# A change to a kernel

A Trainium2 kernel in raw Bass. Each change is traced through the code before it is run; then its result is given, and at the end why.

## The inputs

From the reference program:

~~~python
kernel_name = 'mk_conv_attn_hybrid_d2_conv_nhwc256_r4_64897f'
~~~

The reference program's inputs, by name, type and shape:

~~~text
x: float32 [8, 16, 16, 64]
L0_conv_dw_w: float32 [3, 3, 1, 64]
L0_conv_dw_b: float32 [64]
L0_conv_om_w: float32 [64, 216]
L0_conv_om_b: float32 [216]
L0_conv_vp_w: float32 [64, 64]
L0_conv_vp_b: float32 [64]
L0_conv_op_w: float32 [64, 64]
L1_attn_Wq: float32 [64, 64]
L1_attn_bq: float32 [64]
L1_attn_Wk: float32 [64, 64]
L1_attn_bk: float32 [64]
L1_attn_Wv: float32 [64, 64]
L1_attn_bv: float32 [64]
L1_ffn_gate_w: float32 [64, 16]
L1_ffn_gate_b: float32 [16]
L1_ffn_w1: float32 [16, 64, 128]
L1_ffn_w2: float32 [16, 64, 128]
L1_ffn_w3: float32 [16, 128, 64]
~~~

## The kernel

This version passes the check below. Parts that the changes do not touch are left out, as marked.

~~~python
from contextlib import ExitStack
import concourse.bass as bass
from concourse import mybir
F32 = mybir.dt.float32
F32R = mybir.dt.float32r
BF16 = mybir.dt.bfloat16
I32 = mybir.dt.int32
U32 = mybir.dt.uint32
ALU = mybir.AluOpType
ACT = mybir.ActivationFunctionType
AX_X = mybir.AxisListType.X
P = 128
IMAGES, H, W, C = 8, 16, 16, 64
PIX = H * W
TT = IMAGES * PIX // P
TPI = PIX // P
GROUPS = 8
GC = C // GROUPS
TAPS = 9
OFFSETS = 2 * TAPS
OMJ = 3 * TAPS
DUO = 2
DUOS = GROUPS // DUO
QUADS = 4
SLABS = IMAGES // 2
SELS = 9
ROWS = 120
BANK = 512
PAIRS = (TAPS + 1) // 2
BATCHES = TAPS
WPI = 2 * BATCHES
TRING, PROD, LAG = 3, 4, 1
EXPERTS, HIDDEN = 16, 128
SCALE = float(C) ** -0.5
GN_EPS, LN_EPS = 1e-5, 1e-5
COUPLES = IMAGES // 2
CAP = IMAGES * PIX
DEAD = EXPERTS * CAP
ROW = C + 2
STEPS = (2 * CAP - EXPERTS) // P + EXPERTS
BLANK = 16 * ROW
BLANKS = 9
def positive(value):
    return not isinstance(value, int) or value > 0
def count(eng, value):
    return value if isinstance(value, int) else eng.snap(value)
def spread(ap, dim, n):
    ap = ap.unsqueeze(dim)
    return ap.broadcast_to([n if k == dim else size for k, size in enumerate(ap.shape)])
KEEP = {"pair": P, "fold": 2 * 32, "rows": DUO, "vp_w": 2 * C, "vp_bias": 2 * DUO * GC, "op_w": C, "dw": TAPS,
        "dw_bias": 1, "om_b": QUADS, "kernel_at": QUADS}
START = {"om_w": QUADS * P, "sel": SELS * P, "grid": QUADS * PIX}
KEEP_COLS, START_COLS = sum(KEEP.values()), sum(START.values())
def columns(pack):
    ends, end = [], 0
    for width in pack.values():
        ends.append(slice(end, end + width))
        end += width
    return ends
def conv_stage(nc, d, t_tok, pack, pack_in, slots, blank_in):
    with ExitStack() as ctx:
        def sb(name, shape, dt=F32, where=ctx):
            return where.enter_context(nc.sbuf_tensor(name, shape, dt))
        def sem(name):
            return ctx.enter_context(nc.semaphore(name))
# ... lines 66 to 110 left out
        ps_t = [ctx.enter_context(nc.psum_tensor(f"ps_t{i}", [P, 2, BANK], F32)) for i in range(TRING)]
        ps_d = ctx.enter_context(nc.psum_tensor("ps_d", [P, BANK], F32))
        ps_m = ctx.enter_context(nc.psum_tensor("ps_m", [P, BANK], F32))
# ... lines 114 to 152 left out
        Y, X, M = 0, 1, 2
        REPS = [(Y, 0), (M, 0), (Y, 1), (M, 1), (X, 0), (Y, 2), (M, 2), (Y, 3), (M, 3), (Y, 4), (M, 4),
                (X, 1), (X, 2), (X, 3)]
        JOBS = [("om", 0), ("om", 1), ("v", 0)] + [("rep", r) for r in range(len(REPS))]
        JOBS.insert(2 * LAG + 1, ("out", 0))
        RESIDUAL_AT = 2 * LAG + 1
        TAPS_AT = (4, 5, 7, 8, 10, 11, 13, 14, 16)
        XV_AT = 6
        FIRST = [(Y, 0), (M, 0), (X, 0), (Y, 1), (M, 1), (X, 1), (Y, 2),
                 (M, 2), (X, 2), (Y, 3), (M, 3), (X, 3), (M, 4), (Y, 4)]
        BY_ACT = [job for job in FIRST if job[0] == Y or job == (X, 3)]
        BY_DVE = [job for job in FIRST if job not in BY_ACT]
        TURNED = 2
        FIRST_B = PAIRS - TURNED
        def first_bank(r):
            return ps_m[:, :] if r % 7 == 6 else ps_t[r % 7 // 2][:, r % 7 % 2, :]
        def outs(n, r):
            return len(REPS) * n + r - len(BY_DVE)
        def pair_taps(k):
            return slice(2 * k, min(2 * k + 2, TAPS))
        def product(w, par):
            return prod[(WPI * par + w) % PROD]
        block = ctx.enter_context(nc.Block())
        @block.sync
        def _(sp):
            sp.dma_start(x_turned[:, :, :, :].rearrange("p s y x -> p (s y x)"), d["x_turned"]).then_inc(x_in, 16)
            sp.dma_start(keep[:, :], d["keep"]).then_inc(keep_in, 16)
            sp.dma_start(start[:, :], d["start"]).then_inc(start_in, 16)
            sp.dma_start(t_tok[:, :, :], xview).then_inc(tokens_in, 16)
            sp.dma_start(pack[:, :], d["attention"]).then_inc(pack_in, 16)
            def blank_slots(first, last):
                view = slots[0:DEAD, :].rearrange("(p r) c -> p (r c)", p=P).rearrange("p (j a b) -> p j a b", a=2, b=BLANK)
                for j in range(first, last):
                    sp.dma_start(view[:, j, :, :], spread(blank[:, :], 1, 2)).then_inc(blank_in, 16)
            def fill(n, par):
                used = count(sp, WPI * (n - 1))
                if positive(used):
                    sp.wait_ge(weighted, used)
                for k in range(PAIRS):
                    sp.wait_ge(a_done, PAIRS * n + k + 1)
                    for m in range(DUOS):
                        src = a[32 * m:32 * m + 32, pair_taps(k), :]
                        sp.dma_start(a_rep[par][:, m, pair_taps(k), :],
                                     src.unsqueeze(1).broadcast_to([32, 4, src.shape[1], PIX]))\
                          .then_inc(a_filled[k][m // 2], 16)
            sp.wait_ge(blanked, 1)
            blank_slots(0, 3)
            fill(0, 0)
            blank_slots(3, 5)
            fill(1, 1)
            blank_slots(5, 8)
            sp.dma_start(slots[DEAD:DEAD + P, :], blank[:, 0:ROW]).then_inc(blank_in, 16)
            with sp.Fori(1, IMAGES // 2) as it:
                for par in range(2):
                    fill(2 * it + par, par)
# ... lines 208 to 227 left out
            def values(n, slab):
                if positive(n):
                    pe.wait_ge(om_copied, 2 * n + 2)
                pe.wait_ge(xv_ready, slab + 1)
                for y in range(H):
                    for m in range(DUOS):
                        mm = pe.matmul(ps_m[32 * m:32 * m + 32, 32 * y:32 * y + 32],
                                       xv[:, y, :, :].rearrange("p r x -> p (r x)"),
                                       vp_w[:, :, 16 * m:16 * m + 16], start=True, stop=True)
                mm.then_inc(v_ps, 1)
            def output(i, free_sem, free):
                pe.wait_ge(d_copied, i + 1)
                pe.wait_ge(free_sem, free)
                for t in range(TPI):
                    for h in range(2):
                        mm = pe.matmul(ps_m[:, t * C:(t + 1) * C],
                                       d_sb[:, h * PIX + t * P:h * PIX + (t + 1) * P], op_w,
                                       start=h == 0, stop=h == 1)
                mm.then_inc(out_ps, 1)
            def spread_out(kind, k, bank):
                if k < PAIRS - 1:
                    parts = [(k, 2 * kind), (k, 2 * kind + 1)]
                else:
                    parts = [(0, 6), (1, 7)] if kind == Y else [(2, 8)]
                for s, (q, which) in enumerate(parts):
                    mm = pe.matmul(bank[:, s * PIX:(s + 1) * PIX], sel[:, which, :], om_r[:, q, :],
                                   start=True, stop=True)
                mm.then_inc(rep_ps, 1)
# ... lines 256 to 271 left out
            def replicate(r, n, free_sem, free):
                kind, k = REPS[r]
                pe.wait_ge(free_sem, free)
                if r in (0, 5):
                    pe.wait_ge(om_low, 2 * n + (1 if r == 0 else 2))
                spread_out(kind, k, ps_m[:, :])
            def emptied(t):
                for r in (7 + 2 * t, 8 + 2 * t):
                    if FIRST[r] in BY_ACT:
                        pe.wait_ge(rep_out, BY_ACT.index(FIRST[r]) + 1)
                    else:
                        pe.wait_ge(first_out, BY_DVE.index(FIRST[r]) + 1)
# ... lines 284 to 329 left out
            def freed(s, n):
                kind, r = JOBS[s]
                if kind == "om":
                    return om_copied, 2 * n + r + 1
                return rep_out, outs(n, r + 1)
            def ahead_of(s, n, slab, par, out):
                kind, r = JOBS[s - 1]
                if kind == "out":
                    return (t_done, n - 1) if out else ahead_of(s - 1, n, slab, par, out)
                if kind == "v":
                    return (v_done, slab + 1) if par else ahead_of(s - 1, n, slab, par, out)
                return freed(s - 1, n)
# ... lines 342 to 396 left out
            def values_in(s):
                act.wait_ge(xn_ready, s + 1)
                if positive(s):
                    act.wait_ge(v_ps, s)
                act.activation(xv[:, :, :, :], spread(inner(s), 2, DUO), ACT.Copy).then_inc(xv_ready, 1)
            def copy_offsets(half, n):
                act.wait_ge(om_ps, 2 * n + half + 1)
                if positive(2 * n + half - 1):
                    act.wait_ge(om_low, 2 * n + half - 1)
                bank = ps_m[:, :] if positive(n) else ps_t[0][:, half, :]
                for q in range(2):
                    op = act.activation(om_f[0:ROWS, 2 * half + q, :], bank[0:ROWS, q * PIX:(q + 1) * PIX],
                                        ACT.Identity, bias=om_bias[0:ROWS, 2 * half + q:2 * half + q + 1])
                op.then_inc(om_copied, 1)
            def high_offsets(half, n):
                act.wait_ge(om_copied, 2 * n + half + 1)
                if positive(len(REPS) * n):
                    act.wait_ge(rep_ps, len(REPS) * n)
                act.activation(om_r[0:ROWS, 2 * half:2 * half + 2, :], om_f[0:ROWS, 2 * half:2 * half + 2, :],
                               ACT.Copy).then_inc(om_high, 1)
# ... lines 417 to 438 left out
            def hat(r, n, par):
                kind, k = REPS[r]
                act.wait_ge(rep_out, outs(n, r + 1))
                for dst, done in ((a, a_hat), (b[par], b_done))[kind:(2 if k == PAIRS - 1 else kind + 1)]:
                    v = dst[:, pair_taps(k), :]
                    act.activation(v, v, ACT.Relu, bias=1.0, scale=-1.0).then_inc(done, 1)
            def copy_d(i):
                act.wait_ge(reduced, BATCHES * (i + 1))
                if positive(i):
                    act.wait_ge(out_ps, i)
                act.activation(d_sb[:, :], ps_d[:, :], ACT.Copy).then_inc(d_copied, 1)
# ... lines 450 to 470 left out
            def reps(n, npar, slab):
                for r, (kind, k) in enumerate(REPS):
                    copy_rep(r, n, npar)
                    if r and REPS[r - 1][0] != M:
                        hat(r - 1, n, npar)
                    if r == XV_AT and slab is not None:
                        values_in(slab)
                hat(len(REPS) - 1, n, npar)
# ... lines 479 to 552 left out
            def v_out(slab):
                dve.wait_ge(v_ps, slab + 1)
                if positive(2 * slab):
                    dve.wait_ge(vt_ready, 2 * slab)
                dve.tensor_tensor(v_sb[:, :, :, :, :].rearrange("p y h j c -> p y (h j c)"),
                                  ps_m[:, :].rearrange("p (y c) -> p y c", y=H),
                                  spread(vp_bias, 1, H), ALU.add).then_inc(v_done, 1)
# ... lines 560 to 576 left out
            def residual(i):
                if isinstance(i, int) and i == 0:
                    dve.wait_ge(tokens_in, 16)
                dve.wait_ge(out_ps, i + 1)
                t = t_tok[:, bass.ds(TPI * i, TPI), :].rearrange("p t c -> p (t c)")
                dve.tensor_tensor(t, ps_m[:, 0:TPI * C], t, ALU.add).then_inc(t_done, 1)
            def image(i, par, slab, at_slab, made):
                for w in range(WPI):
                    weight(w, i, par)
                    if par and made and w == 2:
                        v_out(at_slab)
                    if w == RESIDUAL_AT and not (isinstance(i, int) and i == 0):
                        residual(i - 1)
                    if slab is not None and w in TAPS_AT:
                        tap_step(TAPS_AT.index(w), slab)
# ... lines 592 to 594 left out
            def first_out_mask(k):
                dve.wait_ge(rep_ps, FIRST.index((M, k)) + 1)
                if k > 1:
                    dve.wait_ge(a_done, k - 1)
                wide = 2 if k < PAIRS - 1 else 1
                sign = -1.0 if k < TURNED else 1.0
                dve.tensor_scalar(mask[k % 2][:, 0:wide, :].rearrange("p t x -> p (t x)"),
                                  first_bank(FIRST.index((M, k)))[:, 0:wide * PIX], sign, None, ALU.mult)\
                   .then_inc(first_out, 1)
            def first_abs(k):
                dve.wait_ge(rep_ps, FIRST.index((X, k)) + 1)
                dve.tensor_scalar(b[0][:, pair_taps(k), :].rearrange("p t x -> p (t x)").bitcast(I32),
                                  first_bank(FIRST.index((X, k))).bitcast(I32), 0x7FFFFFFF, None, ALU.bitwise_and)\
                   .then_inc(first_out, 1)
            def first_turn(k):
                dve.wait_ge(first_out, BY_DVE.index((X, k)) + 1)
                v = b[0][:, pair_taps(k), :]
                dve.tensor_scalar(v, v, 1.0, 1.0, ALU.min, ALU.subtract).then_inc(first_hat, 1)
            for k in range(PAIRS):
                first_out_mask(k)
                if (X, k) in BY_DVE:
                    first_abs(k)
                if k < TURNED:
                    first_turn(k)
            image(0, 0, 1, None, True)
            image(1, 1, None, 1, True)
            with dve.Fori(1, IMAGES // 2 - 1) as it:
                image(2 * it, 0, it + 1, None, True)
                image(2 * it + 1, 1, None, it + 1, True)
            image(IMAGES - 2, 0, None, None, True)
            image(IMAGES - 1, 1, None, None, False)
            residual(IMAGES - 1)
        @block.gpsimd
        def _(pool):
            pool.memset(minus_half[:, :], -0.5).then_inc(zeroed, 1)
            pool.memset(xpad[:, :, :, :], 0.0).then_inc(zeroed, 1)
            pool.memset(blank[:, :], 1.0).then_inc(blanked, 1)
            pool.wait_ge(zeroed, 2)
            pool.wait_ge(gn_steps, 5)
            pool.tensor_tensor(grstd[:, :], gvar_eps[:, :], minus_half[:, :], ALU.pow).then_inc(gn_pow, 1)
            def low_offsets(half, n):
                if half == 0 and positive(n):
                    pool.wait_ge(a_done, PAIRS * n)
                pool.wait_ge(om_high, 2 * n + half + 1)
                q = slice(2 * half, 2 * half + 2)
                pool.tensor_tensor(om_r[64:ROWS, q, :], om_f[64:ROWS, q, :], om_r[64:ROWS, q, :].bitcast(F32),
                                   ALU.subtract).then_inc(om_low, 1)
            def tables(n, par, slab):
                pool.wait_ge(keep_in, 16)
                pool.wait_ge(om_low, 2 * n + 2)
                pool.wait_ge(v_done, slab + 1)
                if positive(WPI * (n - 1)):
                    pool.wait_ge(sampled, WPI * (n - 1))
                for j in range(DUO):
                    op = pool.tensor_tensor(vt[par][:, :, j, :, :].rearrange("p h y c -> p y h c"),
                                            v_sb[:, :, par, j, :].rearrange("p y (h c) -> p y h c", h=2),
                                            spread(spread(spread(rows[:, j], 1, H), 2, 2), 3, 4), ALU.mult)
                op.then_inc(vt_ready, 1)
            def masked(k, n, par):
                pool.wait_ge(a_hat, PAIRS * n + k + 1)
                if isinstance(n, int) and n == 0:
                    pool.wait_ge(first_out, BY_DVE.index((M, k)) + 1)
                v = a[:, pair_taps(k), :]
                wide = 2 if k < PAIRS - 1 else 1
                pool.tensor_tensor(v, v, mask[(PAIRS * par + k) % 2][:, 0:wide, :], ALU.mult).then_inc(a_done, 1)
            def image(n, par, slab):
                low_offsets(0, n)
                low_offsets(1, n)
                tables(n, par, slab)
                for k in range(PAIRS):
                    masked(k, n, par)
            image(0, 0, 0)
            image(1, 1, 0)
            image(2, 0, 1)
            with pool.Fori(1, IMAGES // 2 - 1) as it:
                image(2 * it + 1, 1, it)
                image(2 * it + 2, 0, it + 1)
            image(IMAGES - 1, 1, SLABS - 1)
ATTENTION = {"q_w": P, "k_w": P, "v_w": P, "v_bias": P, "gate_w": 2 * EXPERTS, "gate_bias": EXPERTS, "ident": P,
             "ones": P, "before": P, "q_bias": 1, "k_bias": 1, "expert_row": EXPERTS, "expert_at": EXPERTS,
             "step_at": 1, "step_row": 1}
ATTENTION_COLS = sum(ATTENTION.values())
def token_stage(nc, d, out, t_tok, pack, pack_in, rows, parts, blank_in):
    K = 2 * TPI
    RING, WRING = 12, 6
    LOADS = 4
    CHUNKS = 2 * COUPLES
    HALF = K // 2
    LN_STEPS = 2 * K + 1
    GATE_STEPS = 2 * K + 3
    with ExitStack() as ctx:
        def sb(name, shape, dt=F32):
            return ctx.enter_context(nc.sbuf_tensor(name, shape, dt))
        def ps(name):
            return ctx.enter_context(nc.psum_tensor(name, [P, 2, BANK], F32))
        def sem(name):
            return ctx.enter_context(nc.semaphore(name))
        two = range(2)
        at = {n: pack[:, cols] for n, cols in zip(ATTENTION, columns(ATTENTION))}
        ident, ones, q_bias, k_bias = at["ident"], at["ones"], at["q_bias"], at["k_bias"]
        minus_half = sb("minus_half2", [P, K])
        stats = [sb(f"ln_stats{s}", [P, K, 6]) for s in two]
        moments = [sb(f"ln_moments{s}", [P, COUPLES, K, 2]) for s in two]
        var_eps = [sb(f"ln_var{s}", [P, COUPLES, K]) for s in two]
        rstd = [sb(f"ln_rstd{s}", [P, COUPLES, K]) for s in two]
        normed = [sb(f"ln_out{s}", [P, TPI, 2, C]) for s in two]
        xt = [sb(f"xt{s}", [P, TPI * P]) for s in two]
        q_s = sb("q_s", [P, PIX])
        k_s = sb("k_s", [P, PIX])
        v_sb = [sb(f"v_tok{b}", [P, TPI, 2, C + 1]) for b in two]
        top = sb("score_max", [P, K])
        ntop = sb("score_nmax", [P, K])
        prob = sb("prob", [P, 2, TPI, PIX])
        prob_t = sb("prob_t", [P, 2, TPI, PIX])
        rsum = sb("prob_rsum", [P, K])
        logit = sb("logit", [P, K, EXPERTS])
        top8 = sb("top8", [P, K, 8])
        idx8 = sb("idx8", [P, K, 8], U32)
        gap = sb("gap", [P, K])
        gap_exp = sb("gap_exp", [P, K])
        gap_sum = sb("gap_sum", [P, K])
        chosen = sb("chosen", [P, K, 2])
        hot = sb("hot", [P, K, 2, EXPERTS])
        hots = sb("hots", [P, K, EXPERTS])
        tally = sb("tally", [P, COUPLES, EXPERTS])
        pick = sb("pick", [P, K, 2, EXPERTS])
        slot_f = sb("slot_f", [P, K, 2])
        slot_at = sb("slot_at", [P, TT, 2], I32)
        stage = sb("stage", [P, TT, 2, ROW])
        full = sb("full", [P, EXPERTS], I32)
        tiles = sb("tiles", [P, EXPERTS], I32)
        flat = sb("flat", [P, EXPERTS])
        ends = sb("ends", [P, EXPERTS])
        skip = sb("skip", [P, EXPERTS])
        past = sb("past", [P, EXPERTS])
        skipped = sb("skipped", [P, EXPERTS])
        sums = sb("sums", [P, 2])
        cols = sb("cols", [P, 2])
        table = sb("table", [2, P], I32)
        x_in = [sb(f"x_in{b}", [P, C + ROW]) for b in range(RING)]
        w_in = [sb(f"w_in{b}", [P, HIDDEN + C]) for b in range(WRING)]
        xs = [sb(f"xs{b}", [P, P]) for b in two]
        gated = [sb(f"gated{b}", [P, P]) for b in two]
        hidden = [sb(f"hidden{b}", [P, P]) for b in two]
        y_sb = [sb(f"y_sb{b}", [P, C]) for b in range(RING)]
        both = [sb(f"both{b}", [P, HALF, 2, C]) for b in range(CHUNKS)]
        added = [sb(f"added{b}", [P, HALF, C]) for b in range(CHUNKS)]
        bank_xv, bank_s, bank_p, bank_go = ps("ps_xv"), ps("ps_s"), ps("ps_p"), ps("ps_go")
        ps_x = [bank_xv[:, 0, 0:PIX], bank_go[:, 0, 0:PIX]]
        ps_qk = bank_xv[:, 0, :].rearrange("p (w x) -> p w x", w=2)
        ps_v = bank_xv[:, 1, 0:2 * P]
        ps_c = bank_xv[:, 1, 0:EXPERTS]
        ps_tab = bank_xv[0:2, 1, P:2 * P]
        ps_s = bank_s[:, :, :].rearrange("p i (t x) -> p i t x", t=TPI)
        ps_p = bank_p[:, :, :].rearrange("p i (k x) -> p i k x", k=TPI)
        ps_g = bank_go[:, 0, 0:K * EXPERTS]
        ps_r = bank_go[:, 0, K * EXPERTS:2 * K * EXPERTS]
        ps_o = bank_go[:, 1, 0:K * (C + 1)].rearrange("p (k c) -> p k c", k=K)
        ps_xt = [bank_xv[:, b, 0:P] for b in two]
        ps_h1 = [bank_s[:, b, 0:P] for b in two]
        ps_h2 = [bank_p[:, b, 0:P] for b in two]
        ps_y = [bank_go[:, b, 0:C] for b in two]
        cleared = sem("cleared2")
        ln_stat = [sem(f"ln_stat{s}") for s in two]
        ln_pow = [sem(f"ln_pow{s}") for s in two]
        ln_done = [sem(f"ln_done{s}") for s in two]
        x_ps = [sem(f"x_ps{s}") for s in two]
        x_done = [sem(f"x_done{s}") for s in two]
        qk_ps = sem("qk_ps")
        v_ps = sem("v_ps2")
        q_done = sem("q_done")
        k_done = sem("k_done")
        v_done = sem("v_done2")
        s_ps = sem("s_ps")
        max_step = sem("max_step")
        exp_done = sem("exp_done")
        p_ps = sem("p_ps")
        p_done = sem("p_done")
        o_ps = sem("o_ps")
        rsum_done = sem("rsum_done")
        res_done = sem("res_done")
        g_ps = sem("g_ps")
        g_step = sem("g_step")
        gap_done = sem("gap_done")
        gap_expd = sem("gap_expd")
        hots_done = sem("hots_done")
        tallied = sem("tallied")
        r_ps = sem("r_ps")
        pick_step = sem("pick_step")
        slot_step = sem("slot_step")
        slot_done = sem("slot_done")
        share_step = sem("share_step")
        share_done = sem("share_done")
        staged = sem("staged")
        placed = sem("placed")
        c_ps = sem("c_ps")
        tab_step = sem("tab_step")
        cols_done = sem("cols_done")
        tab_ps = sem("tab_ps")
        tab_done = sem("tab_done")
        x_here = [sem(f"x_here{b}") for b in range(RING)]
        w_here = [sem(f"w_here{b}") for b in range(WRING)]
        sent = [sem(f"sent{b}") for b in range(RING)]
        xt_ps = sem("xt_ps")
        xs_done = sem("xs_done")
        h_ps = sem("h_ps")
        silu_done = sem("silu_done")
        hidden_done = sem("hidden_done")
        y_ps = sem("y_ps")
        y_done = sem("y_done")
        both_in = [sem(f"both_in{b}") for b in range(CHUNKS)]
        sum_done = sem("sum_done")
        finished = sem("finished")
        stored = sem("stored")
        out_view = out.rearrange("n h w c -> (n h w) c").rearrange("(t p) c -> p t c", p=P)
        parts_view = parts.rearrange("(t p w) c -> p t w c", p=P, w=2)
        w_rows = d["experts"]
        def table_values(eng, line, s, most):
            ahead = min(LOADS, STEPS - s)
            return nc.values_load_multi_w_load_instructions(
                table[line:line + 1, s:s + ahead], engines=(eng.engine,), min_val=0, max_val=most,
                skip_runtime_bounds_check_because="the table's entries are clamped where they are made")[1]
        def uses(s):
            return s // RING + 1
        block = ctx.enter_context(nc.Block())
        @block.sync
        def _(sp):
            sp.wait_ge(tab_done, 1)
            sp.wait_ge(placed, 16 * 2 * TT)
            for s in range(STEPS):
                b = s % RING
                if s % LOADS == 0:
                    at_rows = table_values(sp, 0, s, DEAD)
                row = at_rows[s % LOADS]
                if positive(s - RING + 1):
                    sp.wait_ge(sent[b], 16 * (uses(s) - 1))
                sp.dma_start(x_in[b][:, 0:C], rows[bass.ds(row, P), 0:C]).then_inc(x_here[b], 16)
                sp.dma_start(x_in[b][:, C:C + ROW], rows[bass.ds(row, P), :]).then_inc(x_here[b], 16)
            for b in range(RING):
                sp.wait_ge(sent[b], 16 * ((STEPS - 1 - b) // RING + 1))
            for c in range(0, CHUNKS, 2):
                sp.dma_start(both[c][:, :, :, :], parts_view[:, HALF * c:HALF * (c + 1), :, :]).then_inc(both_in[c], 16)
            for c in range(0, CHUNKS, 2):
                sp.wait_ge(finished, c + 1)
                sp.dma_start(out_view[:, HALF * c:HALF * (c + 1), :], t_tok[:, HALF * c:HALF * (c + 1), :])\
                  .then_inc(stored, 16)
            sp.wait_ge(stored, 16 * CHUNKS)
        @block.vector
        def _(dve):
            def ln_stats(s, q):
                if s:
                    dve.wait_ge(res_done, q + 1)
                for k in range(K):
                    dve.bn_stats(stats[s][:, k, :], t_tok[:, K * q + k, :]).then_inc(ln_stat[s], 1)
            def ln_moments(s, q):
                dve.wait_ge(ln_stat[s], LN_STEPS * q + K)
                for k in range(K):
                    dve.bn_aggr(moments[s][:, q, k, :], stats[s][:, k, :]).then_inc(ln_stat[s], 1)
            def ln_variance(s, q):
                dve.wait_ge(ln_stat[s], LN_STEPS * q + 2 * K)
                dve.tensor_scalar(var_eps[s][:, q, :], moments[s][:, q, :, 1], LN_EPS, None, ALU.add)\
                   .then_inc(ln_stat[s], 1)
            def ln_apply(s, q):
                dve.wait_ge(ln_pow[s], q + 1)
                if positive(q):
                    dve.wait_ge(x_ps[s], q)
                    if s:
                        dve.wait_ge(staged, 2 * q)
                for k in range(K):
                    i, t = divmod(k, TPI)
                    op = dve.tensor_scalar(normed[s][:, t, i, :], t_tok[:, K * q + k, :], moments[s][:, q, k, 0:1],
                                           rstd[s][:, q, k:k + 1], ALU.subtract, ALU.mult)
                op.then_inc(ln_done[s], 1)
            def score_max(q):
                dve.wait_ge(s_ps, q + 1)
                dve.tensor_reduce(top[:, :], bank_s[:, :, :].rearrange("p i (t x) -> p (i t) x", t=TPI), AX_X, ALU.max)\
                   .then_inc(max_step, 1)
            def score_negate(q):
                dve.wait_ge(max_step, 2 * q + 1)
                if positive(q):
                    dve.wait_ge(exp_done, K * q)
                dve.tensor_scalar(ntop[:, :], top[:, :], -SCALE, None, ALU.mult).then_inc(max_step, 1)
            def invert_sums(q):
                dve.wait_ge(o_ps, q + 1)
                dve.reciprocal(rsum[:, :], ps_o[:, :, C]).then_inc(rsum_done, 1)
            def add_values(q):
                dve.wait_ge(rsum_done, q + 1)
                for k in range(K):
                    tokens = t_tok[:, K * q + k, :]
                    op = dve.scalar_tensor_tensor(out=tokens, in0=ps_o[:, k, 0:C], scalar=rsum[:, k:k + 1], in1=tokens,
                                                  op0=ALU.mult, op1=ALU.add)
                op.then_inc(res_done, 1)
            def gate_logits(q):
                dve.wait_ge(g_ps, q + 1)
                dve.tensor_tensor(logit[:, :, :].rearrange("p (i t) e -> p i t e", i=2),
                                  ps_g.rearrange("p (t i e) -> p i t e", t=TPI, i=2),
                                  spread(spread(at["gate_bias"], 1, TPI), 1, 2), ALU.add).then_inc(g_step, 1)
            def top_largest(q):
                dve.wait_ge(g_step, GATE_STEPS * q + 1)
                for k in range(K):
                    dve.max(top8[:, k, :], logit[:, k, :]).then_inc(g_step, 1)
            def top_index(q):
                dve.wait_ge(g_step, GATE_STEPS * q + 1 + K)
                if positive(q):
                    dve.wait_ge(gap_expd, q)
                dve.tensor_tensor(gap[:, :], top8[:, :, 1], top8[:, :, 0], ALU.subtract).then_inc(gap_done, 1)
                for k in range(K):
                    dve.max_index(idx8[:, k, :], top8[:, k, :], logit[:, k, :]).then_inc(g_step, 1)
            def top_hot(q):
                dve.wait_ge(g_step, GATE_STEPS * q + 1 + 2 * K)
# ... lines 905 to 915 left out
            def top_slot(q):
                dve.wait_ge(r_ps, q + 1)
                dve.tensor_tensor(pick[:, :, :, :], hot[:, :, :, :],
                                  spread(ps_r.rearrange("p (k e) -> p k e", k=K), 2, 2), ALU.mult).then_inc(pick_step, 1)
                dve.wait_ge(pick_step, q + 1)
                dve.tensor_reduce(slot_f[:, :, :], pick[:, :, :, :], AX_X, ALU.add).then_inc(slot_step, 1)
                dve.wait_ge(slot_step, q + 1)
                dve.tensor_copy(slot_at[:, K * q:K * (q + 1), :], slot_f[:, :, :]).then_inc(slot_done, 1)
            def top_share(q):
                dve.wait_ge(gap_expd, q + 1)
                dve.tensor_scalar(gap_sum[:, :], gap_exp[:, :], 1.0, None, ALU.add).then_inc(share_step, 1)
                dve.wait_ge(share_step, 2 * q + 1)
                first = stage[:, K * q:K * (q + 1), 0, C]
                dve.reciprocal(first, gap_sum[:, :]).then_inc(share_step, 1)
                dve.wait_ge(share_step, 2 * q + 2)
                dve.tensor_tensor(stage[:, K * q:K * (q + 1), 1, C], gap_exp[:, :], first, ALU.mult)\
                   .then_inc(share_done, 1)
# ... lines 933 to 957 left out
            def keep_x(s):
                dve.wait_ge(xt_ps, s + 1)
                if positive(s - 1):
                    dve.wait_ge(h_ps, s - 1)
                dve.tensor_copy(xs[s % 2][:, :], ps_xt[s % 2]).then_inc(xs_done, 1)
            def hide(s):
                dve.wait_ge(silu_done, s + 1)
                if positive(s - 1):
                    dve.wait_ge(y_ps, s - 1)
                dve.tensor_tensor(hidden[s % 2][:, :], ps_h2[s % 2], gated[s % 2][:, :], ALU.mult).then_inc(hidden_done, 1)
            def finish(q):
                dve.wait_ge(both_in[q], 16)
                dve.tensor_tensor(added[q][:, :, :], both[q][:, :, 0, :], both[q][:, :, 1, :], ALU.add).then_inc(sum_done, 1)
                dve.wait_ge(sum_done, q + 1)
                tokens = t_tok[:, HALF * q:HALF * (q + 1), :]
                dve.tensor_tensor(tokens, added[q][:, :, :], tokens, ALU.add).then_inc(finished, 1)
            def ln(s, q):
                ln_stats(s, q)
                ln_moments(s, q)
                ln_variance(s, q)
            def largest(q):
                score_max(q)
                score_negate(q)
            def residual(q):
                invert_sums(q)
                add_values(q)
            def choose(q):
                gate_logits(q)
                top_largest(q)
                top_index(q)
                top_hot(q)
            def place(q):
                top_slot(q)
                top_share(q)
            dve.wait_ge(pack_in, 16)
            ln(0, 0)
            ln(0, 1)
            ln_apply(0, 0)
            ln(0, 2)
            ln_apply(0, 1)
            ln(0, 3)
            largest(0)
            ln_apply(0, 2)
            residual(0)
            ln(1, 0)
            largest(1)
            ln_apply(1, 0)
            ln_apply(0, 3)
            choose(0)
            residual(1)
            ln(1, 1)
            largest(2)
            ln_apply(1, 1)
            place(0)
            choose(1)
            residual(2)
            ln(1, 2)
            largest(3)
            ln_apply(1, 2)
            place(1)
            choose(2)
            residual(3)
            ln(1, 3)
            place(2)
            ln_apply(1, 3)
            choose(3)
            place(3)
            step_table()
            keep_x(0)
            keep_x(1)
            hide(0)
            for s in range(STEPS):
                if s + 2 < STEPS:
                    keep_x(s + 2)
                if s + 1 < STEPS:
                    hide(s + 1)
            for c in range(CHUNKS):
                finish(c)
        @block.gpsimd
        def _(pool):
            pool.memset(minus_half[:, :], -0.5).then_inc(cleared, 1)
            for b in two:
                pool.memset(v_sb[b][:, :, :, C:C + 1], 1.0).then_inc(cleared, 1)
            pool.iota(stage[:, :, :, C + 1:C + 2].bitcast(I32), [[2 * P, TT], [1, 2]], base=0, channel_multiplier=2)\
                .then_inc(cleared, 1)
            pool.wait_ge(cleared, 4)
            def power(s, q):
                pool.wait_ge(ln_stat[s], LN_STEPS * (q + 1))
                pool.tensor_tensor(rstd[s][:, q, :], var_eps[s][:, q, :], minus_half[:, :], ALU.pow)\
                    .then_inc(ln_pow[s], 1)
            def place(q, half):
                pool.wait_ge(staged, 2 * (q + 1))
                pool.wait_ge(blank_in, 16 * BLANKS)
                pool.wait_ge(slot_done, q + 1)
                pool.wait_ge(share_done, q + 1)
                for k in range(K * q + HALF * half, K * q + HALF * (half + 1)):
                    for w in two:
                        pool.indirect_dma_start(
                            out=rows[:, :], out_offset=bass.IndirectOffsetOnAxis(ap=slot_at[:, k, w:w + 1], axis=0),
                            in_=stage[:, k, w, :], in_offset=None)\
                            .then_inc(placed, 16)
            def send(s):
                b = s % RING
                pool.wait_ge(y_done, s + 1)
                pool.indirect_dma_start(
                    out=parts[:, :],
                    out_offset=bass.IndirectOffsetOnAxis(ap=x_in[b][:, C + ROW - 1:C + ROW].bitcast(I32), axis=0),
                    in_=y_sb[b][:, :], in_offset=None, bounds_check=last_part, oob_is_err=False)\
                    .then_inc(sent[b], 16)
            for q in range(COUPLES):
                power(0, q)
            power(1, 0)
            power(1, 1)
            place(0, 0)
            power(1, 2)
            place(0, 1)
            place(1, 0)
            power(1, 3)
            place(1, 1)
            for q in (2, 3):
                for half in two:
                    place(q, half)
            last_part = pool.snap(2 * TT * P - 1)
            for s in range(STEPS):
                send(s)
        @block.scalar
        def _(act):
            act.wait_ge(pack_in, 16)
            def turned(s, q):
                act.wait_ge(x_ps[s], q + 1)
                if positive(q):
                    act.wait_ge(g_ps if s else v_ps, q)
                act.activation(xt[s][:, :], ps_x[s], ACT.Copy).then_inc(x_done[s], 1)
            def copy_qk(q):
                act.wait_ge(qk_ps, q + 1)
                if positive(q):
                    act.wait_ge(s_ps, q)
                act.activation(q_s[:, :], ps_qk[:, 0, :], ACT.Identity, bias=q_bias).then_inc(q_done, 1)
                act.activation(k_s[:, :], ps_qk[:, 1, :], ACT.Identity, bias=k_bias).then_inc(k_done, 1)
            def copy_v(q):
                act.wait_ge(v_ps, q + 1)
                act.wait_ge(cleared, 4)
                if positive(q - 1):
                    act.wait_ge(o_ps, q - 1)
                act.activation(v_sb[q % 2][:, :, :, 0:C], ps_v.rearrange("p (t i c) -> p t i c", t=TPI, i=2), ACT.Copy)\
                   .then_inc(v_done, 1)
            def exps(q, i):
                act.wait_ge(max_step, 2 * q + 2)
                if positive(q):
                    act.wait_ge(p_ps, 2 * q)
                for t in range(TPI):
                    k = TPI * i + t
                    act.activation(prob[:, i, t, :], ps_s[:, i, t, :], ACT.Exp, bias=ntop[:, k:k + 1], scale=SCALE)\
                       .then_inc(exp_done, 1)
            def copy_p(q, i):
                act.wait_ge(p_ps, 2 * q + i + 1)
                if positive(q):
                    act.wait_ge(o_ps, q)
                act.activation(prob_t[:, i, :, :], ps_p[:, i, :, :], ACT.Copy).then_inc(p_done, 1)
            def keep(q):
                act.wait_ge(ln_done[1], q + 1)
                for i in two:
                    k = K * q + TPI * i
                    act.activation(stage[:, k:k + TPI, :, 0:C], spread(normed[1][:, :, i, :], 2, 2), ACT.Copy)\
                       .then_inc(staged, 1)
            def gap_exps(q):
                act.wait_ge(gap_done, q + 1)
                if positive(q):
                    act.wait_ge(share_done, q)
                act.activation(gap_exp[:, :], gap[:, :], ACT.Exp).then_inc(gap_expd, 1)
            expert_rows = []
            def weights_in(s):
                b = s % WRING
                if s == 0:
                    act.wait_ge(tab_done, 1)
                if s % LOADS == 0:
                    expert_rows.extend(table_values(act, 1, s, (EXPERTS - 1) * P))
                if positive(s - WRING + 1):
                    act.wait_ge(y_ps, s - WRING + 1)
                act.dma_start(w_in[b][:, :], w_rows[bass.ds(expert_rows[s], P), :]).then_inc(w_here[b], 16)
            def silu(s):
                act.wait_ge(h_ps, s + 1)
                if positive(s - 1):
                    act.wait_ge(hidden_done, s - 1)
                act.activation(gated[s % 2][:, :], ps_h1[s % 2], ACT.Silu).then_inc(silu_done, 1)
            def shared(s):
                b = s % RING
                act.wait_ge(y_ps, s + 1)
                if positive(s - RING + 1):
                    act.wait_ge(sent[b], 16 * (uses(s) - 1))
                act.activation(y_sb[b][:, :], ps_y[s % 2], ACT.Copy, scale=x_in[b][:, C + ROW - 2:C + ROW - 1])\
                   .then_inc(y_done, 1)
            def weights(q):
                exps(q, 0)
                exps(q, 1)
            def turned_weights(q):
                copy_p(q, 0)
                copy_p(q, 1)
# ... lines 1156 to 1201 left out
                act.wait_ge(finished, c + 1)
                act.dma_start(out_view[:, HALF * c:HALF * (c + 1), :], t_tok[:, HALF * c:HALF * (c + 1), :])\
                   .then_inc(stored, 16)
        @block.tensor
        def _(pe):
            pe.wait_ge(pack_in, 16)
            def turn(s, q):
                pe.wait_ge(ln_done[s], q + 1)
                if positive(q):
                    pe.wait_ge(pick_step if s else k_done, q)
                for t in range(TPI):
                    mm = pe.transpose(ps_x[s][:, t * P:(t + 1) * P],
                                      normed[s][:, t, :, :].rearrange("p i c -> p (i c)"), ident)
                mm.then_inc(x_ps[s], 1)
            def project_qk(q):
                pe.wait_ge(x_done[0], q + 1)
                for c, n in enumerate(("q_w", "k_w")):
                    mm = pe.matmul(ps_qk[:, c, :], at[n], xt[0][:, :], start=True, stop=True)
                mm.then_inc(qk_ps, 1)
            def project_v(q):
                if positive(q):
                    pe.wait_ge(v_done, q)
                for t in range(TPI):
                    pe.matmul(ps_v[:, t * P:(t + 1) * P], xt[0][:, t * P:(t + 1) * P], at["v_w"], start=True, stop=False)
                    mm = pe.matmul(ps_v[:, t * P:(t + 1) * P], ones, at["v_bias"], start=False, stop=True)
                mm.then_inc(v_ps, 1)
            def scores(q):
                pe.wait_ge(q_done, q + 1)
                pe.wait_ge(k_done, q + 1)
                if positive(q):
                    pe.wait_ge(exp_done, K * q)
                for t in range(TPI):
                    for i in two:
                        h = slice(64 * i, 64 * i + 64)
                        mm = pe.matmul(ps_s[:, i, t, :], q_s[h, t * P:(t + 1) * P], k_s[h, :], start=True, stop=True)
                mm.then_inc(s_ps, 1)
            def turn_p(q):
                for i in two:
                    pe.wait_ge(exp_done, K * q + TPI * (i + 1))
                    if positive(2 * (q - 1) + i + 1):
                        pe.wait_ge(p_done, 2 * (q - 1) + i + 1)
                    for t in range(TPI):
                        for k in range(TPI):
                            mm = pe.transpose(ps_p[:, i, k, t * P:(t + 1) * P], prob[:, i, t, k * P:(k + 1) * P], ident)
                    mm.then_inc(p_ps, 1)
            def values(q):
                pe.wait_ge(v_done, q + 1)
                if positive(q):
                    pe.wait_ge(res_done, q)
                for i in two:
                    pe.wait_ge(p_done, 2 * q + i + 1)
                    for t in range(TPI):
                        for k in range(TPI):
                            mm = pe.matmul(ps_o[:, TPI * i + t, :], prob_t[:, i, k, t * P:(t + 1) * P],
                                           v_sb[q % 2][:, k, i, :], start=k == 0, stop=k == TPI - 1)
                mm.then_inc(o_ps, 1)
            def gate_product(q):
                pe.wait_ge(x_done[1], q + 1)
                for t in range(TPI):
                    mm = pe.matmul(ps_g[:, 2 * EXPERTS * t:2 * EXPERTS * (t + 1)], xt[1][:, t * P:(t + 1) * P],
                                   at["gate_w"], start=True, stop=True)
                mm.then_inc(g_ps, 1)
            def rank(q):
                pe.wait_ge(hots_done, q + 1)
                pe.matmul(ps_r, at["before"], hots[:, :, :].rearrange("p k e -> p (k e)"), start=True, stop=False)
                for k in range(K - 1):
                    pe.matmul(ps_r[:, EXPERTS * (k + 1):], ones, spread(hots[:, k, :], 1, K - 1 - k),
                              start=False, stop=False)
                if positive(q):
                    pe.wait_ge(tallied, q)
                for c in range(q):
                    pe.matmul(ps_r, ones, spread(tally[:, c, :], 1, K), start=False, stop=False)
                pe.matmul(ps_r, ones, spread(at["expert_row"], 1, K), start=False, stop=True).then_inc(r_ps, 1)
            def counts():
                pe.wait_ge(tallied, COUPLES)
                pe.wait_ge(v_done, COUPLES)
                for c in range(COUPLES):
                    mm = pe.matmul(ps_c, ones, tally[:, c, :], start=c == 0, stop=c == COUPLES - 1)
                mm.then_inc(c_ps, 1)
                pe.wait_ge(cols_done, 2)
                pe.matmul(ps_tab, cols[:, :], ident, start=True, stop=True).then_inc(tab_ps, 1)
            def turn_in(s):
                b = s % RING
                pe.wait_ge(x_here[b], 32 * uses(s))
                if positive(s - 1):
                    pe.wait_ge(xs_done, s - 1)
                pe.transpose(ps_xt[s % 2], x_in[b][:, 0:2 * C], ident).then_inc(xt_ps, 1)
            def products(s):
                b = s % WRING
                pe.wait_ge(xs_done, s + 1)
                pe.wait_ge(w_here[b], 16 * (s // WRING + 1))
                if positive(s - 1):
                    pe.wait_ge(hidden_done, s - 1)
                pe.matmul(ps_h1[s % 2], w_in[b][0:C, 0:HIDDEN], xs[s % 2][0:C, :], start=True, stop=True)
                pe.matmul(ps_h2[s % 2], w_in[b][C:P, 0:HIDDEN], xs[s % 2][C:P, :], start=True, stop=True)\
                  .then_inc(h_ps, 1)
            def output(s):
                b = s % WRING
                pe.wait_ge(hidden_done, s + 1)
                if positive(s - 1):
                    pe.wait_ge(y_done, s - 1)
                pe.matmul(ps_y[s % 2], hidden[s % 2][:, :], w_in[b][:, HIDDEN:HIDDEN + C], start=True, stop=True)\
                  .then_inc(y_ps, 1)
            turn(0, 0)
            project_qk(0)
            project_v(0)
            scores(0)
            turn(0, 1)
            project_qk(1)
            turn_p(0)
            values(0)
            scores(1)
            project_v(1)
            turn(0, 2)
            project_qk(2)
            turn(1, 0)
            project_v(2)
            turn_p(1)
            gate_product(0)
            values(1)
            scores(2)
            rank(0)
            turn(0, 3)
            project_qk(3)
            project_v(3)
            turn(1, 1)
            turn_p(2)
            gate_product(1)
            values(2)
            scores(3)
            rank(1)
            turn(1, 2)
            turn_p(3)
            gate_product(2)
            values(3)
            rank(2)
            turn(1, 3)
            gate_product(3)
            rank(3)
            counts()
            turn_in(0)
            turn_in(1)
            products(0)
            for s in range(STEPS):
                if s + 2 < STEPS:
                    turn_in(s + 2)
                if s + 1 < STEPS:
                    products(s + 1)
                output(s)
def shape_arrays(np):
    ident = np.eye(P, dtype=np.float32)
    pair = np.zeros((P, P), np.float32)
    for r in range(P):
        pair[r, r] = pair[r, r ^ 1] = 0.5
    fold = np.zeros((P, 2, 32), np.float32)
    for r in range(P):
        for h in range(2):
            fold[r, h, GC * h + 4 * (r // 64) + r % 4] = 1.0
    rows = (np.arange(P)[:, None] // 16 % DUO == np.arange(DUO)).astype(np.float32)
    sel = np.zeros((P, SELS, P), np.float32)
    at = np.arange(P)
    for which in range(SELS):
        for part in (0, 64):
            sel[part + 8 * min(which, 6) + at // 16, which, at] = 1.0
        if which in (0, 1, 6):
            sel[ROWS, which], sel[ROWS + 1, which] = -(at % 16), 1.0
        if which in (2, 3, 7):
            sel[ROWS, which], sel[ROWS + 2, which] = -(at % 16), 1.0
    grid = np.zeros((P, QUADS, H, W), np.float32)
    grid[ROWS] = 1.0
    grid[ROWS + 1] = np.arange(H)[:, None]
    grid[ROWS + 2] = np.arange(W)[None, :]
    kernel_at = np.zeros((P, QUADS), np.float32)
    for q in range(QUADS):
        for r, (tap, kind) in enumerate(places(q)):
            step = (tap % 3 - 1, tap // 3 - 1, 0)[kind]
            for part in (0, 64):
                kernel_at[part + 8 * r:part + 8 * r + 8, q] = step
    first = np.zeros((P, 1), np.float32)
    first[0] = 1.0
    expert_at = np.arange(EXPERTS, dtype=np.float32)[None, :]
    step_at = at.astype(np.float32).reshape(P, 1)
    return {"ident": ident, "pair": pair, "ones": np.ones((P, P), np.float32),
            "before": (at[:, None] < at[None, :]).astype(np.float32), "expert_row": first * expert_at * CAP,
            "expert_at": np.repeat(expert_at, P, 0), "step_at": step_at, "step_row": step_at * P,
            "fold": fold.reshape(P, -1), "rows": rows, "sel": sel.reshape(P, -1),
            "grid": grid.reshape(P, -1), "kernel_at": kernel_at}
def places(q):
    y, x, m = 1, 0, 2
    rows = [(2 * q, y), (2 * q + 1, y), (2 * q, x), (2 * q + 1, x), (2 * q, m), (2 * q + 1, m)]
    return rows + ([(TAPS - 1, (y, x, m)[q])] if q < 3 else [])
def laid_out(inputs, np):
    f = {k: np.asarray(v) for k, v in inputs.items()}
    rows = lambda v: np.ascontiguousarray(np.repeat(v.reshape(1, -1), P, 0))
    twice = lambda a: np.ascontiguousarray(np.concatenate([a, a], 0))
    om = f["L0_conv_om_w"].reshape(C, GROUPS, OMJ)
    bias = f["L0_conv_om_b"].reshape(GROUPS, OMJ)
    om_w = np.zeros((C, QUADS, P), om.dtype)
    om_b = np.zeros((P, QUADS), bias.dtype)
    for q in range(QUADS):
        for r, (tap, kind) in enumerate(places(q)):
            j = 2 * TAPS + tap if kind == 2 else 2 * tap + kind
            for part in (0, 64):
                om_w[:, q, part + 8 * r:part + 8 * r + 8] = om[:, :, j]
                om_b[part + 8 * r:part + 8 * r + 8, q] = bias[:, j]
    op = f["L0_conv_op_w"].reshape(DUOS, DUO, 2, 4, C).transpose(0, 2, 1, 3, 4)
    op_w = np.zeros((DUOS, 32, C), op.dtype)
    op_w[:, 0:16] = op.reshape(DUOS, 16, C)
    vp_bias = np.repeat(np.tile(f["L0_conv_vp_b"].reshape(DUOS, DUO * GC), (1, 2)), 32, 0)
    vp_w = np.zeros((2, C, 2, C), f["L0_conv_vp_w"].dtype)
    vp_w[0, :, 0] = vp_w[1, :, 1] = f["L0_conv_vp_w"]
    vp_w = vp_w.reshape(P, -1)
    x_turned = f["x"].reshape(SLABS, 2, PIX, C).transpose(1, 3, 0, 2).reshape(P, -1)
    def couple(m):
        both = np.zeros((2, C, 2, m.shape[1]), m.dtype)
        both[0, :, 0] = both[1, :, 1] = m
        return both.reshape(P, -1)
    v_bias = np.zeros((P, 2, C), f["L1_attn_bv"].dtype)
    v_bias[0] = f["L1_attn_bv"]
    experts = np.concatenate([np.concatenate([f["L1_ffn_w1"], f["L1_ffn_w2"]], 1), f["L1_ffn_w3"]], 2)
    return {
        "q_w": couple(f["L1_attn_Wq"].T), "k_w": couple(f["L1_attn_Wk"].T), "v_w": couple(f["L1_attn_Wv"].T),
# ... lines 1424 to 1431 left out
def packed(arrays, np):
    packs = {"keep": KEEP, "start": START, "attention": ATTENTION}
    members = {name for pack in packs.values() for name in pack}
    side = {p: np.ascontiguousarray(np.concatenate([arrays[n] for n in pack], 1)) for p, pack in packs.items()}
    return {**{n: a for n, a in arrays.items() if n not in members}, **side}
def program(nc, d, out):
    rows = nc.dram_tensor("rows", (DEAD + P, ROW), F32).ap()
    parts = nc.dram_tensor("parts", (2 * TT * P, C), F32).ap()
    with ExitStack() as ctx:
        t_tok = ctx.enter_context(nc.sbuf_tensor("t_tok", [P, TT, C], F32))
        pack = ctx.enter_context(nc.sbuf_tensor("attention_pack", [P, ATTENTION_COLS], F32))
        pack_in = ctx.enter_context(nc.semaphore("pack_in"))
        blank_in = ctx.enter_context(nc.semaphore("blank_in"))
        conv_stage(nc, d, t_tok, pack, pack_in, rows, blank_in)
        token_stage(nc, d, out, t_tok, pack, pack_in, rows, parts, blank_in)
def kernel(**inputs):
    import numpy as np
    import concourse.bacc as bacc
    from concourse.bass_utils import run_bass_kernel_spmd
    arrays = packed({**laid_out(inputs, np), **shape_arrays(np)}, np)
    nc = bacc.Bacc("TRN2", target_bir_lowering=False, num_devices=1)
    d = {name: nc.dram_tensor(f"in_{name}", a.shape, mybir.dt.from_np(a.dtype), kind="ExternalInput").ap()
         for name, a in arrays.items()}
    out = nc.dram_tensor("out", (IMAGES, H, W, C), F32, kind="ExternalOutput").ap()
    program(nc, d, out)
    result = run_bass_kernel_spmd(nc, [{f"in_{name}": a for name, a in arrays.items()}], core_ids=[0])
    return result.results[0]["out"]
~~~

## The check

Each version is built for the chip and then run in the instruction-level simulator with its race detector on. The run must end, and the outputs must be finite and agree with the reference within bounds. A version can fail by a data race, a semaphore race, a deadlock, NaN or inf, wrong values, a read of memory that it has not written, or a refusal by the build. The simulator fills memory that was never written with NaN and refuses most reads of bytes that still belong to an earlier tile. The race detector takes semaphore waits and drains, with what follows from them, as order. Queue order serves between TensorE's matmuls and transposes, except in the row-tile case below; on another engine it does not order a compute instruction's write after an earlier compute instruction's read, whatever the distance. It also counts as data races, when nothing orders them, two engines on one PSUM bank and 32-partition quadrant, reads included; two matmuls from different row tiles of one tiling mode into one bank and quadrant; and two Pool instructions in which different Q7 cores both read or both write the same 16 partitions, the cores being counted from each operand's start partition. A wait on an engine's compute instruction covers its earlier compute instructions. Most reads of SBUF or PSUM bytes last written under another tensor's name are refused, padding included.

## Change 1, to the kernel above

~~~diff
--- before.py
+++ after.py
@@ -678,6 +678,7 @@
     K = 2 * TPI
     RING, WRING = 12, 6
     LOADS = 4
+    BUSY, BUSY_FROM = 6, 26
     CHUNKS = 2 * COUPLES
     HALF = K // 2
     LN_STEPS = 2 * K + 1
@@ -1280,6 +1281,12 @@
                 mm.then_inc(c_ps, 1)
                 pe.wait_ge(cols_done, 2)
                 pe.matmul(ps_tab, cols[:, :], ident, start=True, stop=True).then_inc(tab_ps, 1)
+            def keep_busy():
+                pe.wait_ge(exp_done, K * COUPLES)
+                pe.wait_ge(placed, 16 * BUSY_FROM)
+                for _ in range(BUSY):
+                    pe.matmul(bank_s[:, 0, :], ident, prob[:, 0, :, :].rearrange("p t x -> p (t x)"),
+                              start=True, stop=True)
             def turn_in(s):
                 b = s % RING
                 pe.wait_ge(x_here[b], 32 * uses(s))
@@ -1339,6 +1346,7 @@
             gate_product(3)
             rank(3)
             counts()
+            keep_busy()
             turn_in(0)
             turn_in(1)
             products(0)
~~~

### Trace

1. The hunks, in order.
 - Hunk one adds the Python constants `BUSY, BUSY_FROM = 6, 26` in `token_stage`.
 - Hunk two defines `keep_busy`: waits on `exp_done` and `placed`, then six matmuls reading `ident` and `prob[:, 0]` and writing `bank_s[:, 0, :]`.
 - Hunk three calls it on TensorE between `counts()` and `turn_in(0)`.

2. Sizes. `TPI` = 256/128 = 2, `K` = 4, `HALF` = 2, `TT` = 16, `COUPLES` = 4. The first wait is `exp_done` >= 16 and the second is `placed` >= 16*26 = 416. No memory is added.

3. Operand legality. `prob` is `[P, 2, TPI, PIX]` F32, so `prob[:, 0, :, :]` is 2*256 = 512 columns. `bank_s[:, 0, :]` is 512 fp32 = 2 KiB, exactly one bank. `ident` is a 128x128 F32 slice of `pack`, already used by `turn`. TensorE may write PSUM, and `start=True` overwrites. The operands fit.

4. Are the bytes of `prob` written and stable? `exps(q, i)` issues two activations, each `.then_inc(exp_done, 1)`: 4 per couple, 16 after q = 3. The value 16 is the final total, so all of `prob` is written and `weights` has no fifth couple. No later printed line writes `prob`.

5. Does another engine still touch bank 0 of `bank_s`? The readers are `score_max(3)` on Vector and `exps(3, 0)` on Scalar. `exps(3, ...)` waits `max_step` >= 8, which follows `score_max(3)` and `score_negate(3)`; `exp_done` >= 16 covers both. The next reader is `silu(0)` on `ps_h1[0]`, after `h_ps` >= 1, an increment later on TensorE than the busy matmuls. No collision appears.

6. Row tiles. `products(0)` writes `ps_h1[0]` from `w_in[b][0:C]`, a 64-row operand, in the same bank as the 128-row busy matmuls. It first waits `xs_done` >= 1; `keep_x(0)` waits `xt_ps` >= 1, incremented by `turn_in(0)`, which follows the busy matmuls. A wait on an engine's compute instruction covers its earlier compute instructions, so the writes are ordered. The earlier 64-row `scores(3)` is covered through `s_ps` and `exp_done`.

7. Can TensorE block for ever? `place(3, ...)` on Pool needs `staged` >= 8, `blank_in` >= 144, `slot_done` >= 4 and `share_done` >= 4. `slot_done` comes from `top_slot(3)` after `rank(3)`, which is ahead of `keep_busy` on TensorE. `staged` comes from `keep(3)`, after `ln_apply(1, 3)`; its Vector inputs precede `keep_x(0)`. The left-out `step_table` sits after `place(3)` on Vector, and `counts` already interacts with it before the new wait. Nothing printed in the chain to 32 placements needs `turn_in`, so `placed` reaches 512.

8. What increments `placed`? Each `place(q, half)` runs two values of `k` times two of `w`: four indirect DMAs, each `.then_inc(placed, 16)`. Eight calls give 32 DMAs and 512. The Pool order is (0,0), (0,1), (1,0), (1,1), (2,0), (2,1), (3,0), (3,1). After `place(2, 1)` 24 DMAs are issued; `place(3, 0)` issues numbers 25 to 28 and `place(3, 1)` 29 to 32.

9. Is 416 met by one determined set of increments? Between DMA 26 and DMA 27 the loop has no wait at all. The waits at the head of `place(3, 1)` name `staged`, `blank_in`, `slot_done` and `share_done`, none of which follows from a placement completing. TensorE's passing of 416 gates nothing on Pool. So DMAs 25 to 32, and even earlier ones, can be in flight together on one semaphore.

10. Does queue order fix the set? The Trainium skill's page "DMA: Bandwidth & Descriptors" says a DMA adds its 16 as single increments from engines that finish independently, and that with two in flight on one semaphore a later DMA's early increments can fill the count before the earlier one lands. So 416 can be met by numbers 1 to 26 whole, or with part of 27 or 28 standing in for a piece of 26. Different increments can meet the wait.

11. Does the old user differ? SP waits `placed` >= 16*2*TT = 512, the full total, which only all increments together can meet. `x_here`, `w_here` and `sent` are split by ring slot, their reuse gated by waits. The new intermediate count has no such gate. The matmuls consume nothing from `rows`, so no data depends on the threshold, yet the wait itself stays ambiguous.

12. Weighing. Memory, PSUM, values and progress all close. The remaining fault is `pe.wait_ge(placed, 16 * BUSY_FROM)`, present on any schedule because no edge separates DMA 26 from DMA 27. The likely report is a semaphore race on `placed`; the residual doubt is whether the detector treats Pool's DMAs on one semaphore as ordered.

Verdict before the run: it fails with a semaphore race (chance of passing: 17 in 100).

### Result

The version failed with a semaphore race.

~~~text
SemaphoreRace: PE (I-5633) waits for semaphore $185 placed >= 416, which can be met by Pool (I-4276) (incremented it to 16), Pool (I-4279) (incremented it to 32), Pool (I-4282) (incremented it to 48), Pool (I-4285) (incremented it to 64), Pool (I-4294) (incremented it to 80), Pool (I-4297) (incremented it to 96), Pool (I-4300) (incremented it to 112), Pool (I-4303) (incremented it to 128), Pool (I-4310) (incremented it to 144), Pool (I-4313) (incremented it to 160), Pool (I-4316) (incremented it to 176), Pool (I-4319) (incremented it to 192), Pool (I-4328) (incremented it to 208), Pool (I-4331) (incremented it to 224), Pool (I-4334) (incremented it to 240), Pool (I-4337) (incremented it to 256), Pool (I-4344) (incremented it to 272), Pool (I-4347) (incremented it to 288), Pool (I-4350) (incremented it to 304), Pool (I-4353) (incremented it to 320), Pool (I-4360) (incremented it to 336), 
~~~

## Trying a fix

Steps 8 to 10 found it: PE's `placed` >= 416 draws on 32 unordered Pool DMAs totalling 512; the printed list breaks off at 336. The 416 needs a total of its own, so the last six DMAs take a second semaphore, which SP also awaits; BUSY_FROM stays exact.

~~~diff
--- before.py
+++ after.py
@@ -789,4 +789,5 @@
         staged = sem("staged")
         placed = sem("placed")
+        placed_late = sem("placed_late")
         c_ps = sem("c_ps")
         tab_step = sem("tab_step")
@@ -822,5 +823,6 @@
         def _(sp):
             sp.wait_ge(tab_done, 1)
-            sp.wait_ge(placed, 16 * 2 * TT)
+            sp.wait_ge(placed, 16 * BUSY_FROM)
+            sp.wait_ge(placed_late, 16 * (2 * TT - BUSY_FROM))
             for s in range(STEPS):
                 b = s % RING
@@ -1057,5 +1059,5 @@
                             out=rows[:, :], out_offset=bass.IndirectOffsetOnAxis(ap=slot_at[:, k, w:w + 1], axis=0),
                             in_=stage[:, k, w, :], in_offset=None)\
-                            .then_inc(placed, 16)
+                            .then_inc(placed if 2 * k + w < BUSY_FROM else placed_late, 16)
             def send(s):
                 b = s % RING
~~~

DMA index `2 * k + w` runs from 0 to 31 in Pool order, so 26 DMAs give `placed` exactly 416 and six give `placed_late` 96. Each wait then needs every increment of its semaphore, and SP still waits for all 32. The risks are one more semaphore after $185, about 53 printed ones following it, and a left-out line that might wait for `placed` at 512. Both look unlikely, and the busy matmuls' PSUM order was already sound. Chance of passing: 91 in 100.

The patched version passed the check.

The run confirms that the two exact totals pass the check; the patched version was not run on a chip. The patch cures the fault: TensorE's wait now names every increment of `placed`, and SP still waits for all 32 placements. It keeps the six matmuls, at the price of one more semaphore. The pass also settles the forecast's doubt about a left-out wait for 512. No other printed place needs mending.

## Why change 1 failed

The rule comes from the Trainium skill's DMA page: a DMA's 16 increments come from engines that finish independently, so a later DMA in flight can fill an earlier one's count. Before the change, the one printed wait on `placed` named the full total, which needs every increment.

On a chip an early pass would only start six matmuls early. They read `ident` and `prob` and nothing from `rows`, and `exp_done` still guards them, so only the checker objects (not run).

The trace in hindsight. Step 9 decided it, with the count in step 8 and the rule in step 10. One phrase in step 9 is false: "TensorE's passing of 416 gates nothing on Pool". `send(0)` waits for `y_done`, which follows `output(0)`, behind the new wait on TensorE. What it does not gate is any placement, so the finding stands.

Step 4's claim that `weights` has no fifth couple and step 7's claim of progress rest partly on left-out ScalarE calls; step 7 also rests on the left-out `step_table`. The pass of the patched version, which keeps the six matmuls, settles both for the simulator. The failing result had already settled step 12's doubt whether Pool's DMAs on one semaphore count as ordered.

To carry over. When a new wait names an intermediate count of a semaphore that several DMAs raise, check that something holds back the next DMA until that count is reached; otherwise that count does not identify what finished, while the full total, or a semaphore of its own for the later DMAs, does.
